# A change to a kernel

A Trainium2 kernel in raw Bass. Each change is traced through the code before it is run; then its result is given, and at the end why.

## The inputs

The reference program's inputs, by name, type and shape:

~~~text
x: float32 [6250, 64]
src: int32 [206250]
dst: int32 [206250]
edge_type_8: int32 [206250]
edge_weight: float32 [206250]
L0_gnn_conv_W: float32 [4, 64, 64]
L0_gnn_conv_b: float32 [4, 64]
L0_gnn_att_W: float32 [4, 1, 128]
L0_gnn_conv_nw: float32 [4, 64]
L0_gnn_conv_nb: float32 [4, 64]
L0_gnn_hid_W: float32 [4, 64, 64]
L0_gnn_hid_b: float32 [4, 64]
L0_gnn_hid_nw: float32 [4, 64]
L0_gnn_hid_nb: float32 [4, 64]
L1_gnn_head_w: float32 [64]
L1_gnn_head_b: float32 [1]
L1_gnn_tail_w: float32 [64]
L1_gnn_tail_b: float32 [1]
L1_gnn_rel_w: float32 [8]
L2_gnn_W1_root: float32 [64, 64]
L2_gnn_W1_rel: float32 [64, 64]
L2_gnn_b1: float32 [64]
L2_gnn_W2_root: float32 [64, 64]
L2_gnn_W2_rel: float32 [64, 64]
L2_gnn_b2: float32 [64]
~~~

## The kernel

This version passes the check below. Parts that the changes do not touch are left out, as marked.

~~~python
from contextlib import ExitStack
import concourse.bass as bass
from concourse import mybir
F32 = mybir.dt.float32
BF16 = mybir.dt.bfloat16
U8 = mybir.dt.uint8
FP8 = mybir.dt.float8e4
I32 = mybir.dt.int32
ALU = mybir.AluOpType
ACT = mybir.ActivationFunctionType
AX = mybir.AxisListType.X
P = 128
N = 6250
F = 64
E = 206250
NB = -(-N // P)
NP = NB * P
LAST = N - (NB - 1) * P
TT = -(-E // P)
TF = 1620
EP = P * TF
LAYERS = 4
NTYPES = 8
CH = 30
NCH = TF // CH
PB = 10
NBK = CH // PB
TC = 108
TR = 124
NR = TT // TR
GR = 4
NQ = 13
AHEAD = 4
WR = 6
RING = NQ * GR
PR = GR // 2
PRING = NQ * PR
NPAIR = TT // 2
GIT = TT // RING
WIN = 2 * P
FMAX = 3.4028234e38
ONE_FP8 = 56.0
TOP = 87.0
CAP = 1.0e38
SATURATED = 6.0e37
LEAST = 1.0e-37
TINY = 1.1754944e-38
DVE_HIGH = 43
ROOF = 3.0e19
EPS = 1e-5
ALL = [(0, NB)]
PARTS = [(0, 12), (12, 24), (24, 36), (36, NB)]
FAR = 1000000
DOWN = 2.0 ** -20
assert TT % RING == 0 and TF % CH == 0 and NR * TR == TT and TF % TC == 0 and NCH % 2 == 0
def gnn(nc, x_in, src, dst, etype, eweight, conv_W, conv_b, att_W, conv_nw, conv_nb, hid_W, hid_b, hid_nw, hid_nb,
        head_w, head_b, tail_w, tail_b, rel_w, W1_root, W1_rel, b1, W2_root, W2_rel, b2, out):
    with ExitStack() as ctx:
        def sb(name, shape, dt=F32):
            return ctx.enter_context(nc.sbuf_tensor(name, shape, dt))
        def sem(name):
            return ctx.enter_context(nc.semaphore(name))
        def dram(name, shape, dt=F32):
            return nc.dram_tensor(name, shape, dt, kind="Internal").ap()
# ... lines 65 to 77 left out
        x_d = [dram(f"x_d{u}", (NP, F)) for u in range(4)]
        rel_d = dram("rel_d", (P, TF))
        pads = [(src_pad, src), (dst_pad, dst), (ety_pad, etype), (ew_pad, eweight)]
        arena = sb("arena", [P, 19845])
        X = sb("X", [P, NB, F])
        V = sb("V", [P, NB, F])
        xT = sb("xT", [P, NP])
        flats = sb("flats", [P, 2, TF])
        cont = sb("cont", [P, TF])
        reset = sb("reset", [P, TF])
# ... lines 88 to 90 left out
        ident = sb("ident", [P, P])
# ... lines 92 to 101 left out
        gath = sb("gath", [P, NB])
        small = sb("small", [P, 6, NB])
# ... lines 104 to 106 left out
        rowc = sb("rowc", [1, 3, P])
# ... lines 108 to 125 left out
        VF = V[:, :, :].rearrange("p j f -> p (j f)")
        SQ = flats[:, :, :].rearrange("p a t -> p (a t)")[:, 0:NB * F].rearrange("p (j f) -> p j f", f=F)
        peF, zF = flats[:, 0, :], flats[:, 1, :]
        junk = VF[:, 1400:1400 + TF]
        relF = reset[:, :]
        def view(at, n, dt=F32):
            v = arena[:, at:at + n]
            return v if dt == F32 else v.bitcast(dt)
        at = 0
        srcFi = view(0, TF, I32)
        dstFi = view(TF, TF, I32)
        lowF = view(2 * TF, TF)
        etyF = view(3 * TF, TF, I32)
        at = 4 * TF
        base_bc = view(at, TT); at += TT
        rows = [view(at + i * NR * P, NR * P) for i in range(3)]; at += 3 * NR * P
        dstT = view(at, TT); at += TT
        srcT = view(at, TT, I32); at += TT
        wT0 = view(at, TT); at += TT
        base_i = arena[0:1, 0:TT].bitcast(I32)
        assert at <= 19845
        oha = arena[:, :].bitcast(U8)[:, 0:TF * NB].rearrange("p (t a) -> p t a", a=NB)
        acc = arena[0:F, 0:NP + WIN]
        at = NP + WIN
        onewin = arena[:, at:at + WR * GR * WIN].rearrange("p (r w) -> p r w", r=WR * GR); at += WR * GR * WIN
        rowbuf = arena[:, at:at + RING * F].rearrange("p (r f) -> p r f", r=RING); at += RING * F
        g_rel = view(at, TT); at += TT
        g_w = view(at, TT); at += TT
        assert at <= 19845
        g_src = cont[:, 0:TT].bitcast(I32)
        g_base = reset[0:1, 0:TT].bitcast(I32)
        exr = VF[:, 0:NR * P]
        dstrows = xT[:, 0:NB * P].bitcast(I32)
        psum = ctx.enter_context(nc.psum_tensor("psum", [P, 8, 512], F32))
        pb = [psum[:, i, :] for i in range(8)]
        tb = [pb[6], pb[7]]
        memz = sem("memz"); padz = sem("padz"); padded = sem("padded"); loaded = sem("loaded")
        consts = sem("consts"); identz = sem("identz")
        low_ready = sem("low_ready"); low_psum = sem("low_psum"); low_copied = sem("low_copied")
        low_stored = sem("low_stored")
        rows_ready = sem("rows_ready"); tr_psum = sem("tr_psum"); tr_copied = sem("tr_copied")
        w_psum = sem("w_psum"); w_copied = sem("w_copied")
        bb_psum = sem("bb_psum"); bb_copied = sem("bb_copied")
        tile_row = sem("tile_row"); drows = sem("drows"); rp_ready = sem("rp_ready"); rp_psum = sem("rp_psum")
# ... lines 170 to 182 left out
        scan_ready = sem("scan_ready"); scan_stored = sem("scan_stored"); ends_gathered = [sem(f"ends_gathered{g}") for g in range(len(PARTS))]
        var_ready = sem("var_ready"); std_ready = sem("std_ready")
        mm_psum = sem("mm_psum"); mm_read = sem("mm_read")
        ex_rows = sem("ex_rows"); g_loaded = sem("g_loaded"); gw_ready = sem("gw_ready")
# ... lines 187 to 193 left out
        at_psum = sem("at_psum"); at_read = sem("at_read")
        NXG = -(-NB // 4)
        NMG = -(-NB // 8)
        ENDS_PER = 16 * NB
        NLOAD = 29
        block = ctx.enter_context(nc.Block())
        def node_dram(a):
            n = (NB - 1) * P
            return a[0:n, :].rearrange("(j p) f -> p j f", p=P), a[n:N, :]
        @block.sync
        def _(sp):
# ... lines 205 to 241 left out
            for tile, pad in zip(rows, (dst_pad, src_pad, ew_pad)):
                v = pad[0:TT * P].rearrange("(c r e) -> r c e", r=TR, e=P)
                dstv = tile[0:TR, :].rearrange("r (c e) -> r c e", e=P)
                sp.dma_start(dstv if pad is ew_pad else dstv.bitcast(I32), v).then_inc(tile_row, 16)
            for c in range(TF // TC):
                sp.wait_ge(low_copied, c + 1)
# ... lines 248 to 252 left out
            with sp.Fori(1, NCH // 2) as i:
                for h in range(2):
                    sp.wait_ge(oh_made, i * 2 + (h - 1))
                    sp.sem_inc(sp_ok, 1)
                    sp.dma_start(onehots[bass.ds(i * 2 + (h - 2), 1)].rearrange("a p e -> (a p) e"), ohb[:, h, :]).then_inc(oh_saved[h], 16)
                    sp.dma_start(bcast[:, h, :], lows[bass.ds(i * 2 + h, 1), :].rearrange("a e -> (a e)").partition_broadcast(P)).then_inc(bc_loaded[h], 16)
            for h in range(2):
                sp.wait_ge(oh_made, NCH - 1 + h)
                sp.dma_start(onehots[NCH - 2 + h], ohb[:, h, :]).then_inc(oh_saved[h], 16)
            sp.wait_ge(rp_copied, 1)
            sp.dma_start(rowptr_d[0:NP].rearrange("(j p) -> j p", p=P), picked[0:NB, 0, :, :].rearrange("j a b -> j (a b)")[:, 0:P]).then_inc(rp_stored, 16)
            sp.dma_start(rowptr_d[NP:NP + 1].unsqueeze(0), ones_row[0:1, 0:1]).then_inc(rp_stored, 16)
            sp.wait_ge(rp_stored, 32)
            sp.dma_start(picked[0:NB, 1, :, :].rearrange("j a b -> j (a b)")[:, 0:P], rowptr_d[1:NP + 1].rearrange("(j p) -> j p", p=P)).then_inc(rp_loaded, 16)
            sp.wait_ge(rel_ready, 1)
            sp.wait_ge(tr_copied, 8)
            sp.wait_ge(w_copied, 4)
            sp.dma_start(relT_d, dstT).then_inc(tile_saved, 16)
            sp.dma_start(srcT_d, srcT).then_inc(tile_saved, 16)
            sp.dma_start(wT_d, wT0).then_inc(tile_saved, 16)
            sp.dma_start(base_d, base_i).then_inc(tile_saved, 16)
            sp.wait_ge(rel_w_ready, 1)
            sp.dma_start(rel_d, reset[:, :]).then_inc(tile_saved, 16)
            sp.wait_ge(heads_zero, 1)
            sp.dma_start(heads_d.rearrange("(p t) a -> p (t a)", t=TF), zF).then_inc(heads_loaded, 16)
            def pick_loads(k):
                for h in range(2):
                    if k == 0:
                        sp.wait_ge(oh_saved[h], 16 * (NCH // 2))
                    else:
                        sp.wait_ge(pick_psum, k * NCH - (1 - h))
                    sp.dma_start(ohb[:, h, :], onehots[h]).then_inc(oh_loaded[h], 16)
                with sp.Fori(1, NCH // 2) as i:
                    for h in range(2):
                        sp.wait_ge(pick_psum, i * 2 + (k * NCH - (1 - h)))
                        sp.sem_inc(sp_ok, 1)
                        sp.dma_start(ohb[:, h, :], onehots[bass.ds(i * 2 + h, 1)].rearrange("a p e -> (a p) e")).then_inc(oh_loaded[h], 16)
            def heads_in(n):
                sp.wait_ge(heads_done, ENDS_PER * (n + 1))
                sp.dma_start(zF, heads_d.rearrange("(p t) a -> p (t a)", t=TF)).then_inc(heads_loaded, 16)
            def scan_out(n, tile):
                sp.wait_ge(scan_ready, n + 1)
                sp.dma_start(scans_d.rearrange("(p t) a -> p (t a)", t=TF), tile).then_inc(scan_stored, 16)
            for k in range(LAYERS):
                pick_loads(k)
                heads_in(k)
                scan_out(k, zF)
            whole, tail = node_dram(x_in)
            sp.wait_ge(x_ready, 2 * LAYERS + 1)
            sp.dma_start(V[:, 0:NB - 1, :], whole).then_inc(x_back, 16)
            sp.dma_start(V[0:LAST, NB - 1, :], tail).then_inc(x_back, 16)
            sp.wait_ge(x_ready, 2 * LAYERS + 2)
            sp.dma_start(relF, rel_d).then_inc(x_back, 16)
            pick_loads(LAYERS)
            heads_in(LAYERS)
            scan_out(LAYERS, zF)
            heads_in(LAYERS + 1)
            scan_out(LAYERS + 1, peF)
            sp.wait_ge(scan_stored, 16 * (LAYERS + 2))
            sp.wait_ge(arena_free, 1)
            sp.dma_start(exr[0:TR, :].rearrange("r (c e) -> r c e", e=P),
                         scans_d[0:TT * P, :].rearrange("(c r e) a -> r c (e a)", r=TR, e=P)).then_inc(ex_rows, 16)
            sp.dma_start(g_rel, relT_d).then_inc(g_loaded, 16)
            sp.wait_ge(ex_rows, 16)
            scan_out(LAYERS + 2, zF)
            sp.dma_start(g_src, srcT_d).then_inc(g_loaded, 16)
            sp.dma_start(g_base, base_d).then_inc(g_loaded, 16)
            for u in range(4):
                sp.wait_ge(x_ready, 2 * LAYERS + 2 + u)
                sp.dma_start(x_d[u].rearrange("(j p) f -> p j f", p=P), X[:, :, :]).then_inc(x_stored, 16)
                if u == 2:
                    sp.dma_start(V[:, :, :], x_d[1].rearrange("(j p) f -> p j f", p=P)).then_inc(x_back, 16)
                if u == 3:
                    sp.dma_start(g_w, wT_d).then_inc(g_loaded, 16)
            sp.wait_ge(x_ready, 2 * LAYERS + 6)
            whole, tail = node_dram(out)
            sp.dma_start(whole, X[:, 0:NB - 1, :]).then_inc(out_stored, 16)
            sp.dma_start(tail, X[0:LAST, NB - 1, :]).then_inc(out_stored, 16)
            sp.wait_ge(out_stored, 32)
        @block.gpsimd
        def _(pool):
            nc.gpsimd.iota(iota_row[:, :], pattern=[[1, WIN]], base=0, channel_multiplier=0,
                           allow_small_or_imprecise_dtypes=True).then_inc(consts, 1)
            nc.gpsimd.iota(iota_col[:, :], pattern=[[0, 1]], base=0, channel_multiplier=1,
                           allow_small_or_imprecise_dtypes=True).then_inc(consts, 1)
            nc.gpsimd.iota(node_id[:, :], pattern=[[P, NB]], base=0, channel_multiplier=1,
                           allow_small_or_imprecise_dtypes=True).then_inc(consts, 1)
            pool.wait_ge(rp_ready, 1)
            for j in range(NB):
                nc.gpsimd.indirect_dma_start(out=dstrows[:, j * P:(j + 1) * P], out_offset=None,
                                             in_=dst_pad.rearrange("(t e) -> t e", e=P),
                                             in_offset=bass.IndirectOffsetOnAxis(ap=starts[:, j:j + 1], axis=0)).then_inc(drows, 16)
            pool.wait_ge(mask_free, 1)
            for a in range(DVE_HIGH, NB):
                nc.gpsimd.tensor_scalar(oha[:, :, a], peF, float(a), None, ALU.is_equal).then_inc(pool_masked, 1)
            def scatter_heads(n):
                pool.wait_ge(spread_ready, n + 1)
                pool.wait_ge(heads_loaded, 16 * (n + 1))
                for j in range(NB):
                    nc.gpsimd.indirect_dma_start(out=heads_d, out_offset=bass.IndirectOffsetOnAxis(ap=starts[:, j:j + 1], axis=0),
                                                 in_=spread[:, j:j + 1], in_offset=None).then_inc(heads_done, 16)
            def gather_ends(n, stored):
                pool.wait_ge(scan_stored, 16 * stored)
                for g, (lo, hi) in enumerate(PARTS):
                    for j in range(lo, hi):
                        nc.gpsimd.indirect_dma_start(out=gath[:, j:j + 1], out_offset=None, in_=scans_d,
                                                     in_offset=bass.IndirectOffsetOnAxis(ap=ends[:, j:j + 1], axis=0)).then_inc(ends_gathered[g], 16)
            for k in range(LAYERS):
                scatter_heads(k)
                gather_ends(k, k + 1)
            scatter_heads(LAYERS)
            gather_ends(LAYERS, LAYERS + 1)
            scatter_heads(LAYERS + 1)
            gather_ends(LAYERS + 1, LAYERS + 3)
            for u in range(4):
                pool.wait_ge(x_stored, 16 * (u + 1))
                with pool.Fori(0, GIT) as i:
                    for h in range(NQ):
                        if h % AHEAD == 0:
                            pool.wait_ge(idx_ready, i * NQ + (u * NQ * GIT + min(h + AHEAD, NQ)))
                            pool.sem_inc(pool_ok, 1)
                        for j in range(GR):
                            nc.gpsimd.indirect_dma_start(out=rowbuf[:, h * GR + j, :], out_offset=None, in_=x_d[u],
                                                         in_offset=bass.IndirectOffsetOnAxis(ap=stage[:, h, j:j + 1], axis=0)).then_inc(landed[h], 16)
        @block.scalar
        def _(act):
            act.wait_ge(memz, 3)
            for c in range(TF // TC):
                act.wait_ge(low_psum, c + 1)
                nc.scalar.copy(VF[0:TC, c * P // 4:(c + 1) * P // 4].bitcast(U8), tb[c % 2][0:TC, 0:P]).then_inc(low_copied, 1)
            for a, (tile, done) in enumerate([(dstT, tr_copied), (srcT, tr_copied), (wT0, w_copied)]):
                for g in range(4):
                    n = min(4, NR - 4 * g) * TR
                    act.wait_ge(tr_psum if a < 2 else w_psum, 4 * a + g + 1 if a < 2 else g + 2)
                    nc.scalar.copy(tile[:, 4 * g * TR:4 * g * TR + n], tb[g % 2][:, 0:n]).then_inc(done, 1)
            for g in range(4):
                act.wait_ge(bb_psum, g + 1)
                nc.scalar.copy(base_bc[:, g * (TT // 4):(g + 1) * (TT // 4)], pb[g][:, 0:TT // 4]).then_inc(bb_copied, 1)
            act.wait_ge(half_ready, 1)
            act.wait_ge(bb_copied, 4)
            for j in range(NB):
                if j >= 1:
                    act.wait_ge(counted, j)
                nc.scalar.activation(xT[:, 0:TT], base_bc, ACT.Sign, bias=gath[:, j:j + 1], scale=-1.0,
                                     accum_out=small[:, 0, j:j + 1]).then_inc(counted, 1)
            def copy_xt(e):
                for g in range(NXG):
                    n = min(4, NB - 4 * g) * P
                    act.wait_ge(xt_psum, e * NXG + g + 1)
                    nc.scalar.copy(xT[0:F, g * 512:g * 512 + n], tb[g % 2][0:F, 0:n]).then_inc(xt_copied, 1)
            norm_parts = [0]
            def root(parts):
                for lo, hi in parts:
                    norm_parts[0] += 1
                    act.wait_ge(square_me, norm_parts[0])
                    nc.scalar.activation(SQ[:, lo:hi, :], V[:, lo:hi, :], ACT.Square, scale=DOWN ** 0.5).then_inc(squared, 1)
                    act.wait_ge(var_ready, norm_parts[0])
                    nc.scalar.activation(small[:, 1, lo:hi], small[:, 0, lo:hi], ACT.Sqrt, bias=epsb[:, 0:1],
                                         scale=1.0 / F).then_inc(std_ready, 1)
            for k in range(LAYERS):
                copy_xt(2 * k)
                act.wait_ge(logit_ready, k + 1)
                nc.scalar.activation(peF, peF, ACT.Exp).then_inc(exp_ready, 1)
                root(PARTS)
                copy_xt(2 * k + 1)
# ... lines 418 to 420 left out
            act.wait_ge(logit_ready, LAYERS + 1)
            nc.scalar.activation(peF, peF, ACT.Exp).then_inc(exp_ready, 1)
            act.wait_ge(arena_free, 1)
            for g in range(4):
                n = min(4, NR - 4 * g) * TR
                act.wait_ge(gw_ready, g + 1)
                nc.scalar.copy(g_w[:, 4 * g * TR:4 * g * TR + n], tb[g % 2][:, 0:n]).then_inc(w_copied, 1)
            act.wait_ge(g_loaded, 48)
            for u in range(4):
                if u in (1, 2):
                    copy_xt(2 * LAYERS + u)
                def stage_part(h, lo):
                    nc.scalar.copy(stage[:, h, :], g_src[:, lo]).then_inc(idx_ready, 1)
                    nc.scalar.copy(edges[:, 0, h, :], g_rel[:, lo]).then_inc(edge_ready, 1)
                    nc.scalar.copy(edges[:, 1, h, :], g_w[:, lo]).then_inc(edge_ready, 1)
                if u == 3:
                    act.wait_ge(g_loaded, 64)
                for h in range(NQ):
                    if u:
                        act.wait_ge(sum_psum, u * NPAIR - (NQ - 1 - h) * PR)
                    stage_part(h, slice(h * GR, (h + 1) * GR))
                with act.Fori(1, GIT) as i:
                    for h in range(NQ):
                        act.wait_ge(sum_psum, i * PRING + (u * NPAIR - (NQ - 1 - h) * PR))
                        stage_part(h, bass.ds(i * RING + h * GR, GR))
                if u != 1:
                    root(ALL)
        @block.tensor
        def _(pe):
# ... lines 450 to 468 left out
            for a in range(3):
                for g in range(4):
                    if a or g >= 2:
                        n = 4 * a + g - 1
                        pe.wait_ge(tr_copied, min(n, 8))
                        if n > 8:
                            pe.wait_ge(w_copied, n - 8)
                    for c in range(4 * g, min(4 * g + 4, NR)):
                        mm = nc.tensor.transpose(tb[g % 2][:, (c - 4 * g) * TR:(c - 4 * g + 1) * TR],
                                                 rows[a][0:TR, c * P:(c + 1) * P], ident[0:TR, 0:TR])
                    mm.then_inc(tr_psum if a < 2 else w_psum, 1)
                if a == 0:
                    pe.wait_ge(tr_copied, 4)
                    for g in range(4):
                        nc.tensor.matmul(pb[g][:, 0:TT // 4], ones_row[0:1, :], dstT[0:1, g * (TT // 4):(g + 1) * (TT // 4)],
                                         start=True, stop=True).then_inc(bb_psum, 1)
            pe.wait_ge(w_copied, 4)
            pe.wait_ge(rp_ready, 2)
            nc.tensor.transpose(tb[0][0:NB, 0:P], small[:, 2, :], ident[:, :]).then_inc(rp_psum, 1)
            pe.wait_ge(rp_loaded, 16)
            nc.tensor.transpose(tb[1][:, 0:NB], picked[0:NB, 1, :, :].rearrange("j a b -> j (a b)")[:, 0:P],
                                ident[0:NB, 0:NB]).then_inc(en_psum, 1)
            pe.wait_ge(last_ready, 1)
            nc.tensor.transpose(tb[0][0:1, 0:P], lastc[:, :], ident[:, :]).then_inc(row_psum, 1)
            pe.wait_ge(idx_ready_n, 1)
            def transpose_x(e):
                pe.wait_ge(x_ready, e + 1 if e < 2 * LAYERS else e + 2)
                for g in range(NXG):
                    if e or g >= 2:
                        pe.wait_ge(xt_copied, e * NXG + g - 1)
                    for j in range(4 * g, min(4 * g + 4, NB)):
                        mm = nc.tensor.transpose(tb[g % 2][0:F, (j - 4 * g) * P:(j - 4 * g + 1) * P], X[:, j, :], ident[:, :])
                    mm.then_inc(xt_psum, 1)
                pe.wait_ge(xt_copied, (e + 1) * NXG)
            def scalars(k):
                for j in range(NB):
                    mm = nc.tensor.matmul(pb[0][:, 2 * j:2 * j + 2], xT[0:F + 1, j * P:(j + 1) * P], uv[:, k, :],
                                          start=True, stop=True)
                mm.then_inc(pq_psum, 1)
            def pick(k):
                pe.wait_ge(table_ready, k + 1)
                def chunk(h):
                    for b in range(NBK):
                        for t in range(PB):
                            c = (b * PB + t) * P
                            for r in range(3):
                                mm = nc.tensor.matmul(pb[h * NBK + b][:, t * NB:(t + 1) * NB], ohb[:, h, c:c + P].bitcast(FP8),
                                                      table[:, r, :], start=(r == 0), stop=(r == 2))
                    mm.then_inc(pick_psum, 1)
                for h in range(2):
                    pe.wait_ge(oh_loaded[h], 16 * (k * (NCH // 2) + 1))
                    if k:
                        pe.wait_ge(pick_read, k * NCH - 1 + h)
                    chunk(h)
                with pe.Fori(1, NCH // 2) as i:
                    for h in range(2):
                        pe.wait_ge(oh_loaded[h], i * 16 + 16 * (k * (NCH // 2) + 1))
                        pe.wait_ge(pick_read, i * 2 + (k * NCH - 1 + h))
                        pe.sem_inc(pe_ok, 1)
                        chunk(h)
            def carries(n):
                pe.wait_ge(last_ready, n + 2)
                nc.tensor.transpose(tb[0][0:1, 0:P], lastc[:, :], ident[:, :]).then_inc(row_psum, 1)
                pe.wait_ge(crow_ready, n + 1)
                nc.tensor.transpose(tb[1][:, 0:1], row_b[0:1, 0:P], ident[0:1, 0:1]).then_inc(col_psum, 1)
            def products(n, weights, more=None):
                for g in range(NMG):
                    if g >= 6:
                        pe.wait_ge(mm_read, n * NMG + g - 5)
                    for j in range(8 * g, min(8 * g + 8, NB)):
                        o = pb[g % 6][:, (j - 8 * g) * F:(j - 8 * g + 1) * F]
                        mm = nc.tensor.matmul(o, xT[0:F + 1, j * P:(j + 1) * P], weights, start=True, stop=more is None)
                        if more is not None:
                            mm = nc.tensor.matmul(o, acc[:, j * P:(j + 1) * P], more, start=False, stop=True)
                    mm.then_inc(mm_psum, 1)
            for k in range(LAYERS):
                transpose_x(2 * k)
                scalars(k)
                pick(k)
                carries(2 * k)
                carries(2 * k + 1)
                transpose_x(2 * k + 1)
                products(k, hidT[:, k, :])
            transpose_x(2 * LAYERS)
            scalars(LAYERS)
            pick(LAYERS)
            for n in range(4):
                if n == 3:
                    pe.wait_ge(ex_rows, 16)
                    for g in range(4):
                        if g >= 2:
                            pe.wait_ge(w_copied, 4 + g - 1)
                        for c in range(4 * g, min(4 * g + 4, NR)):
                            mm = nc.tensor.transpose(tb[g % 2][:, (c - 4 * g) * TR:(c - 4 * g + 1) * TR],
                                                     exr[0:TR, c * P:(c + 1) * P], ident[0:TR, 0:TR])
                        mm.then_inc(gw_ready, 1)
                    pe.wait_ge(w_copied, 8)
                carries(2 * LAYERS + n)
            def sums(u):
                def part(h, turns, parts):
                    pe.wait_ge(landed[h], turns)
                    pe.wait_ge(win_ready, parts)
                    for j in range(PR):
                        for s in range(2):
                            w = (h % WR) * GR + 2 * j + s
                            mm = nc.tensor.matmul(pb[(h * PR + j) % 8][0:F, 0:WIN], rowbuf[:, h * GR + 2 * j + s, :], onewin[:, w, :],
                                                  start=(s == 0), stop=(s == 1))
                        mm.then_inc(sum_psum, 1)
                with pe.Fori(0, GIT) as i:
                    for h in range(NQ):
                        part(h, i * (16 * GR) + 16 * GR * (u * GIT + 1), i * NQ + (u * GIT * NQ + h + 1))
            def acc_rows(n):
                pe.wait_ge(added, (4 if n else 1) * NPAIR)
                for g in range(NMG):
                    if g >= 6:
                        pe.wait_ge(at_read, n * NMG + g - 5)
                    for j in range(8 * g, min(8 * g + 8, NB)):
                        mm = nc.tensor.transpose(pb[g % 6][:, (j - 8 * g) * F:(j - 8 * g + 1) * F], acc[:, j * P:(j + 1) * P],
                                                 ident[0:F, 0:F])
                    mm.then_inc(at_psum, 1)
            for u in range(4):
                if u in (1, 2):
                    transpose_x(2 * LAYERS + u)
                sums(u)
                if u == 0:
                    acc_rows(0)
                elif u == 3:
                    acc_rows(1)
                else:
                    pe.wait_ge(added, (u + 1) * NPAIR)
                    products(LAYERS + u - 1, rootT[:, u - 1, :], relsT[:, u - 1, :])
        @block.vector
        def _(dve):
            count = [0]
            def link(ins):
                count[0] += 1
                ins.then_inc(link_done, 1)
                dve.wait_ge(link_done, count[0])
# ... lines 607 to 612 left out
            dve.wait_ge(consts, 3)
            nc.vector.tensor_scalar(ident[:, :], iota_row[:, 0:P], iota_col[:, 0:1], None, ALU.is_equal).then_inc(identz, 2)
            dve.wait_ge(loaded, 16 * NLOAD)
            link(nc.vector.tensor_scalar(junk.bitcast(I32), srcFi, 127, None, ALU.bitwise_and))
# ... lines 617 to 630 left out
            for a in range(2):
                nc.vector.tensor_copy(rows[a][0:TR, :], rows[a][0:TR, :].bitcast(I32)).then_inc(rows_ready, 1)
            nc.vector.tensor_scalar(gath[:, :], node_id[:, :], 0.5, None, ALU.subtract).then_inc(half_ready, 1)
            def columns(h):
                nc.vector.tensor_scalar(ohb[:, h, :], bcast[:, h, :], iota_col[:, 0:1], ONE_FP8, ALU.is_equal,
                                        ALU.mult).then_inc(oh_made, 1)
            for h in range(2):
                dve.wait_ge(bc_loaded[h], 16)
# ... lines 639 to 647 left out
            dve.wait_ge(padded, 160)
            nc.vector.tensor_copy(starts[:, :], small[:, 1, :]).then_inc(rp_ready, 1)
            dve.wait_ge(tr_copied, 4)
            link(nc.vector.tensor_copy(base_i, dstT[0:1, :]))
# ... lines 652 to 661 left out
            link(nc.vector.tensor_tensor(small[:, 2, :], small[:, 2, :], small[:, 3, :], ALU.add))
            nc.vector.tensor_copy(starts[:, :], small[:, 2, :]).then_inc(rp_ready, 1)
            dve.wait_ge(rp_psum, 1)
            nc.vector.tensor_copy(picked[0:NB, 0, :, :].rearrange("j a b -> j (a b)")[:, 0:P], tb[0][0:NB, 0:P]).then_inc(rp_copied, 1)
# ... lines 666 to 693 left out
            def bc(v, lo, hi):
                return v[:, lo:hi].unsqueeze(2).to_broadcast([P, hi - lo, F])
# ... lines 696 to 711 left out
            def rmsnorm(l, which, lo, hi):
                scale_rows(lo, hi)
                w = norms[:, which, l, :].unsqueeze(1).to_broadcast([P, hi - lo, F])
                b = norms[:, which + 1, l, :].unsqueeze(1).to_broadcast([P, hi - lo, F])
                v = V[:, lo:hi, :]
                link(nc.vector.tensor_tensor(v, v, bc(small[:, 3, :], lo, hi), ALU.mult))
                link(nc.vector.tensor_tensor(v, v, w, ALU.mult))
                ins = nc.vector.tensor_tensor(X[:, lo:hi, :], v, b, ALU.add)
                if hi == NB:
                    ins.then_inc(x_ready, 1)
                else:
                    link(ins)
            def layernorm():
                link(nc.vector.tensor_reduce(small[:, 4, :], V[:, :, :], AX, ALU.add))
                link(nc.vector.tensor_scalar(small[:, 4, :], small[:, 4, :], 1.0 / F, None, ALU.mult))
                link(nc.vector.tensor_tensor(V[:, :, :], V[:, :, :], bc(small[:, 4, :], 0, NB), ALU.subtract))
                scale_rows(0, NB)
                nc.vector.tensor_tensor(X[:, :, :], V[:, :, :], bc(small[:, 3, :], 0, NB), ALU.mult).then_inc(x_ready, 1)
            def pick(k):
                dve.wait_ge(pq_psum, k + 1)
                link(nc.vector.tensor_copy(pqs[:, :, :], pb[0][:, 0:2 * NB].rearrange("p (j c) -> p j c", c=2)))
                nc.vector.tensor_copy(spread[:, :], pqs[:, :, 1]).then_inc(spread_ready, 1)
                link(nc.vector.tensor_copy(table[:, 0, :], pqs[:, :, 0]))
                link(nc.vector.tensor_tensor(rest[:, 0, :], pqs[:, :, 0], table[:, 0, :], ALU.subtract))
                link(nc.vector.tensor_copy(table[:, 1, :], rest[:, 0, :]))
                link(nc.vector.tensor_tensor(rest[:, 1, :], rest[:, 0, :], table[:, 1, :], ALU.subtract))
                nc.vector.tensor_copy(table[:, 2, :], rest[:, 1, :]).then_inc(table_ready, 1)
                base = k * NCH
                with dve.Fori(0, NCH // 2) as i:
                    for h in range(2):
                        t = i * (2 * CH) + h * CH
                        dve.wait_ge(pick_psum, i * 2 + (base + h + 1))
                        banks = psum[:, h * NBK:(h + 1) * NBK, 0:PB * NB].rearrange("p b (t a) -> p b t a", a=NB)
                        nc.vector.tensor_tensor(picked[:, h, :, :].rearrange("p (b t) a -> p b t a", t=PB), banks,
                                                oha[:, bass.ds(t, CH), :].rearrange("p (b t) a -> p b t a", t=PB),
                                                ALU.mult).then_inc(pick_read, 1)
                        dve.wait_ge(pick_read, i * 2 + (base + h + 1))
                        dve.sem_inc(dve_ok, 1)
                        nc.vector.tensor_reduce(peF[:, bass.ds(t, CH)], picked[:, h, :, :], AX, ALU.add).then_inc(pick_sum, 1)
                dve.wait_ge(pick_sum, base + NCH)
            def scan(n, tile, data, factors, row, op0, op1, first):
                link(nc.vector.tensor_tensor_scan(junk, factors, data, first, op0, op1))
                nc.vector.tensor_copy(lastc[:, :], junk[:, TF - 1:TF]).then_inc(last_ready, 1)
                dve.wait_ge(row_psum, n + 2)
                link(nc.vector.tensor_copy(row_a[:, :], tb[0][0:1, 0:P]))
                link(nc.vector.memset(row_b[:, 0:1], first))
                nc.vector.tensor_tensor_scan(row_b[:, 1:P + 1], row, row_a[:, :], first, op0, op1).then_inc(crow_ready, 1)
                dve.wait_ge(col_psum, n + 1)
                link(nc.vector.tensor_copy(carry[:, :], tb[1][:, 0:1]))
                return nc.vector.tensor_tensor_scan(tile, factors, data, carry[:, 0:1], op0, op1)
            def spread_heads(n, event):
                dve.wait_ge(heads_loaded, 16 * (event + 2))
                link(scan(n, zF, zF, cont[:, :], rowc[:, 0, :], ALU.mult, ALU.add, 0.0))
            def all_ends(times):
                for g, (lo, hi) in enumerate(PARTS):
                    dve.wait_ge(ends_gathered[g], 16 * (hi - lo) * times)
            for k in range(LAYERS):
# ... lines 769 to 771 left out
                link(nc.vector.scalar_tensor_tensor(peF, peF, 0.2, peF, ALU.mult, ALU.max))
                nc.vector.tensor_scalar(peF, peF, TOP, None, ALU.min).then_inc(logit_ready, 1)
                dve.wait_ge(exp_ready, k + 1)
                link(nc.vector.scalar_tensor_tensor(peF, peF, TINY, peF, ALU.is_ge, ALU.mult))
                scan(2 * k + 1, zF, peF, reset[:, :], rowc[:, 1, :], ALU.min, ALU.add, 0.0).then_inc(scan_ready, 1)
                for g, (lo, hi) in enumerate(PARTS):
                    dve.wait_ge(ends_gathered[g], 16 * (hi - lo) * (k + 1))
# ... lines 779 to 787 left out
                for g in range(NMG):
                    lo, hi = 8 * g, min(8 * g + 8, NB)
                    dve.wait_ge(mm_psum, k * NMG + g + 1)
                    ins = nc.vector.scalar_tensor_tensor(V[:, lo:hi, :], pb[g % 6][:, 0:(hi - lo) * F].rearrange("p (j f) -> p j f", f=F),
                                                         0.0, X[:, lo:hi, :], ALU.max, ALU.add)
                    ins.then_inc(mm_read, 1)
                dve.wait_ge(mm_read, (k + 1) * NMG)
                rmsnorm(k, 2, 0, NB)
            dve.wait_ge(x_back, 32)
            link(nc.vector.tensor_tensor(V[:, :, :], V[:, :, :], X[:, :, :], ALU.add))
            layernorm()
            pick(LAYERS)
            nc.vector.memset(row_a[:, :], 0.0).then_inc(arena_free, 1)
            spread_heads(2 * LAYERS, LAYERS)
            dve.wait_ge(x_back, 48)
            link(nc.vector.tensor_tensor(peF, peF, zF, ALU.add))
            link(nc.vector.tensor_tensor(peF, peF, relF, ALU.add))
            link(nc.vector.tensor_scalar(reset[:, :], cont[:, :], 1.0, CAP, ALU.subtract, ALU.mult))
            scan(2 * LAYERS + 1, zF, peF, reset[:, :], rowc[:, 2, :], ALU.add, ALU.max, -CAP).then_inc(scan_ready, 1)
            all_ends(LAYERS + 1)
            nc.vector.tensor_copy(spread[:, :], gath[:, :]).then_inc(spread_ready, 1)
            spread_heads(2 * LAYERS + 2, LAYERS + 1)
            link(nc.vector.tensor_tensor(peF, peF, zF, ALU.subtract))
            nc.vector.tensor_scalar(peF, peF, 0.0, None, ALU.min).then_inc(logit_ready, 1)
            dve.wait_ge(exp_ready, LAYERS + 1)
            nc.vector.memset(row_a[:, :], 0.0).then_inc(scan_ready, 1)
            link(nc.vector.tensor_scalar(reset[:, :], cont[:, :], CAP, None, ALU.mult))
            dve.wait_ge(gw_ready, 4)
            scan(2 * LAYERS + 3, zF, peF, reset[:, :], rowc[:, 1, :], ALU.min, ALU.add, 0.0).then_inc(scan_ready, 1)
            all_ends(LAYERS + 2)
            link(nc.vector.reciprocal(small[:, 5, :], gath[:, :]))
            def sums(u, weighted):
                link(nc.vector.memset(acc, 0.0))
                def windows(h, parts):
                    dve.wait_ge(edge_ready, parts)
                    for j in range(GR):
                        ins = nc.vector.tensor_scalar(onewin[:, (h % WR) * GR + j, :], iota_row[:, :], edges[:, 0, h, j:j + 1],
                                                      edges[:, 1, h, j:j + 1] if weighted else None, ALU.is_equal,
                                                      *([ALU.mult] if weighted else []))
                    ins.then_inc(win_ready, 1)
                def add_part(h, t0, count):
                    for j in range(PR):
                        first = nc.vector.value_load(g_base[0:1, bass.ds(t0 + 2 * j, 1)], min_val=0, max_val=N - 1)
                        dve.wait_ge(sum_psum, count + (j + 1))
                        win = acc[:, bass.ds(first, WIN)]
                        nc.vector.tensor_tensor(win, pb[(h * PR + j) % 8][0:F, 0:WIN], win, ALU.add).then_inc(added, 1)
                        dve.wait_ge(added, count + (j + 1))
                with dve.Fori(0, GIT) as i:
                    for h in range(-1, NQ):
                        if h + 1 < NQ:
                            windows(h + 1, i * (2 * NQ) + 2 * (u * GIT * NQ + h + 2))
                        if h >= 0:
                            add_part(h, i * RING + h * GR, i * PRING + (u * NPAIR + h * PR))
                dve.wait_ge(added, (u + 1) * NPAIR)
            dve.wait_ge(g_loaded, 48)
            dve.wait_ge(w_copied, 8)
            sums(0, True)
            def from_acc(n, scale):
                for g in range(NMG):
                    lo, hi = 8 * g, min(8 * g + 8, NB)
                    dve.wait_ge(at_psum, n * NMG + g + 1)
                    p = pb[g % 6][:, 0:(hi - lo) * F].rearrange("p (j f) -> p j f", f=F)
                    if scale:
                        nc.vector.tensor_tensor(V[:, lo:hi, :], p, small[:, 5, lo:hi].unsqueeze(2).to_broadcast([P, hi - lo, F]),
                                                ALU.mult).then_inc(at_read, 1)
                    else:
                        nc.vector.tensor_tensor(V[:, lo:hi, :], p, X[:, lo:hi, :], ALU.add).then_inc(at_read, 1)
                dve.wait_ge(at_read, (n + 1) * NMG)
                if scale:
                    link(nc.vector.tensor_tensor(V[:, :, :], V[:, :, :], X[:, :, :], ALU.add))
            from_acc(0, True)
            layernorm()
            for u in (1, 2):
                sums(u, False)
                if u == 2:
                    dve.wait_ge(x_back, 64)
                for g in range(NMG):
                    lo, hi = 8 * g, min(8 * g + 8, NB)
                    dve.wait_ge(mm_psum, (LAYERS + u - 1) * NMG + g + 1)
                    p = pb[g % 6][:, 0:(hi - lo) * F].rearrange("p (j f) -> p j f", f=F)
                    if u == 1:
                        nc.vector.tensor_scalar(X[:, lo:hi, :], p, 0.0, None, ALU.max).then_inc(mm_read, 1)
                    else:
                        nc.vector.scalar_tensor_tensor(V[:, lo:hi, :], p, 0.0, V[:, lo:hi, :], ALU.max, ALU.add).then_inc(mm_read, 1)
                dve.wait_ge(mm_read, (LAYERS + u) * NMG)
                if u == 1:
                    nc.vector.memset(row_a[:, :], 0.0).then_inc(x_ready, 1)
# ... lines 875 to 879 left out
_INS = ['x', 'src', 'dst', 'edge_type_8', 'edge_weight', 'L0_gnn_conv_W', 'L0_gnn_conv_b', 'L0_gnn_att_W', 'L0_gnn_conv_nw',
# ... lines 881 to 883 left out
def kernel(**inputs):
# ... lines 885 to 890 left out
    for name in _INS:
        a = _np.ascontiguousarray(inputs[name])
        arrays[f"in_{name}_dram"] = a
        args.append(nc.dram_tensor(f"in_{name}_dram", a.shape, _mybir.dt.from_np(a.dtype), kind="ExternalInput").ap())
    args.append(nc.dram_tensor("out_dram", (N, F), _mybir.dt.float32, kind="ExternalOutput").ap())
# ... lines 896 to 899 left out
~~~

## The check

Each version is built for the chip and then run in the instruction-level simulator with its race detector on. The run must end, and the outputs must be finite and agree with the reference within bounds. A version can fail by a data race, a semaphore race, a deadlock, NaN or inf, wrong values, a read of memory that it has not written, or a refusal by the build. The simulator fills memory that was never written with NaN and refuses most reads of bytes that still belong to an earlier tile.

## Change 1, to the kernel above

~~~diff
--- before.py
+++ after.py
@@ -145,10 +145,10 @@
         base_i = arena[0:1, 0:TT].bitcast(I32)
         assert at <= 19845
         oha = arena[:, :].bitcast(U8)[:, 0:TF * NB].rearrange("p (t a) -> p t a", a=NB)
-        acc = arena[0:F, 0:NP + WIN]
+        acc = arena[0:F + 1, 0:NP + WIN]
         at = NP + WIN
         onewin = arena[:, at:at + WR * GR * WIN].rearrange("p (r w) -> p r w", r=WR * GR); at += WR * GR * WIN
-        rowbuf = arena[:, at:at + RING * F].rearrange("p (r f) -> p r f", r=RING); at += RING * F
+        rowbuf = arena[:, at:at + RING * (F + 1)].rearrange("p (r f) -> p r f", r=RING); at += RING * (F + 1)
         g_rel = view(at, TT); at += TT
         g_w = view(at, TT); at += TT
         assert at <= 19845
@@ -314,7 +314,6 @@
                          scans_d[0:TT * P, :].rearrange("(c r e) a -> r c (e a)", r=TR, e=P)).then_inc(ex_rows, 16)
             sp.dma_start(g_rel, relT_d).then_inc(g_loaded, 16)
             sp.wait_ge(ex_rows, 16)
-            scan_out(LAYERS + 2, zF)
             sp.dma_start(g_src, srcT_d).then_inc(g_loaded, 16)
             sp.dma_start(g_base, base_d).then_inc(g_loaded, 16)
             for u in range(4):
@@ -363,7 +362,6 @@
             scatter_heads(LAYERS)
             gather_ends(LAYERS, LAYERS + 1)
             scatter_heads(LAYERS + 1)
-            gather_ends(LAYERS + 1, LAYERS + 3)
             for u in range(4):
                 pool.wait_ge(x_stored, 16 * (u + 1))
                 with pool.Fori(0, GIT) as i:
@@ -372,7 +370,7 @@
                             pool.wait_ge(idx_ready, i * NQ + (u * NQ * GIT + min(h + AHEAD, NQ)))
                             pool.sem_inc(pool_ok, 1)
                         for j in range(GR):
-                            nc.gpsimd.indirect_dma_start(out=rowbuf[:, h * GR + j, :], out_offset=None, in_=x_d[u],
+                            nc.gpsimd.indirect_dma_start(out=rowbuf[:, h * GR + j, 0:F], out_offset=None, in_=x_d[u],
                                                          in_offset=bass.IndirectOffsetOnAxis(ap=stage[:, h, j:j + 1], axis=0)).then_inc(landed[h], 16)
         @block.scalar
         def _(act):
@@ -539,7 +537,7 @@
                         o = pb[g % 6][:, (j - 8 * g) * F:(j - 8 * g + 1) * F]
                         mm = nc.tensor.matmul(o, xT[0:F + 1, j * P:(j + 1) * P], weights, start=True, stop=more is None)
                         if more is not None:
-                            mm = nc.tensor.matmul(o, acc[:, j * P:(j + 1) * P], more, start=False, stop=True)
+                            mm = nc.tensor.matmul(o, acc[0:F, j * P:(j + 1) * P], more, start=False, stop=True)
                     mm.then_inc(mm_psum, 1)
             for k in range(LAYERS):
                 transpose_x(2 * k)
@@ -552,26 +550,26 @@
             transpose_x(2 * LAYERS)
             scalars(LAYERS)
             pick(LAYERS)
-            for n in range(4):
-                if n == 3:
-                    pe.wait_ge(ex_rows, 16)
-                    for g in range(4):
-                        if g >= 2:
-                            pe.wait_ge(w_copied, 4 + g - 1)
-                        for c in range(4 * g, min(4 * g + 4, NR)):
-                            mm = nc.tensor.transpose(tb[g % 2][:, (c - 4 * g) * TR:(c - 4 * g + 1) * TR],
-                                                     exr[0:TR, c * P:(c + 1) * P], ident[0:TR, 0:TR])
-                        mm.then_inc(gw_ready, 1)
-                    pe.wait_ge(w_copied, 8)
+            for n in range(3):
                 carries(2 * LAYERS + n)
+            pe.wait_ge(ex_rows, 16)
+            for g in range(4):
+                if g >= 2:
+                    pe.wait_ge(w_copied, 4 + g - 1)
+                for c in range(4 * g, min(4 * g + 4, NR)):
+                    mm = nc.tensor.transpose(tb[g % 2][:, (c - 4 * g) * TR:(c - 4 * g + 1) * TR], exr[0:TR, c * P:(c + 1) * P],
+                                             ident[0:TR, 0:TR])
+                mm.then_inc(gw_ready, 1)
+            pe.wait_ge(w_copied, 8)
             def sums(u):
+                M = F + 1 if u == 0 else F
                 def part(h, turns, parts):
                     pe.wait_ge(landed[h], turns)
                     pe.wait_ge(win_ready, parts)
                     for j in range(PR):
                         for s in range(2):
                             w = (h % WR) * GR + 2 * j + s
-                            mm = nc.tensor.matmul(pb[(h * PR + j) % 8][0:F, 0:WIN], rowbuf[:, h * GR + 2 * j + s, :], onewin[:, w, :],
+                            mm = nc.tensor.matmul(pb[(h * PR + j) % 8][0:M, 0:WIN], rowbuf[:, h * GR + 2 * j + s, 0:M], onewin[:, w, :],
                                                   start=(s == 0), stop=(s == 1))
                         mm.then_inc(sum_psum, 1)
                 with pe.Fori(0, GIT) as i:
@@ -579,12 +577,13 @@
                         part(h, i * (16 * GR) + 16 * GR * (u * GIT + 1), i * NQ + (u * GIT * NQ + h + 1))
             def acc_rows(n):
                 pe.wait_ge(added, (4 if n else 1) * NPAIR)
-                for g in range(NMG):
+                M = F + 1 if n == 0 else F
+                for g in range(NB // 7):
                     if g >= 6:
-                        pe.wait_ge(at_read, n * NMG + g - 5)
-                    for j in range(8 * g, min(8 * g + 8, NB)):
-                        mm = nc.tensor.transpose(pb[g % 6][:, (j - 8 * g) * F:(j - 8 * g + 1) * F], acc[:, j * P:(j + 1) * P],
-                                                 ident[0:F, 0:F])
+                        pe.wait_ge(at_read, n * (NB // 7) + g - 5)
+                    for j in range(7):
+                        mm = nc.tensor.transpose(pb[g % 6][:, j * M:(j + 1) * M], acc[0:M, (7 * g + j) * P:(7 * g + j + 1) * P],
+                                                 ident[0:M, 0:M])
                     mm.then_inc(at_psum, 1)
             for u in range(4):
                 if u in (1, 2):
@@ -811,13 +810,10 @@
             nc.vector.tensor_scalar(peF, peF, 0.0, None, ALU.min).then_inc(logit_ready, 1)
             dve.wait_ge(exp_ready, LAYERS + 1)
             nc.vector.memset(row_a[:, :], 0.0).then_inc(scan_ready, 1)
-            link(nc.vector.tensor_scalar(reset[:, :], cont[:, :], CAP, None, ALU.mult))
-            dve.wait_ge(gw_ready, 4)
-            scan(2 * LAYERS + 3, zF, peF, reset[:, :], rowc[:, 1, :], ALU.min, ALU.add, 0.0).then_inc(scan_ready, 1)
-            all_ends(LAYERS + 2)
-            link(nc.vector.reciprocal(small[:, 5, :], gath[:, :]))
+            link(nc.vector.memset(rowbuf[:, :, F:F + 1], 1.0))
             def sums(u, weighted):
                 link(nc.vector.memset(acc, 0.0))
+                M = F + 1 if u == 0 else F
                 def windows(h, parts):
                     dve.wait_ge(edge_ready, parts)
                     for j in range(GR):
@@ -829,8 +825,8 @@
                     for j in range(PR):
                         first = nc.vector.value_load(g_base[0:1, bass.ds(t0 + 2 * j, 1)], min_val=0, max_val=N - 1)
                         dve.wait_ge(sum_psum, count + (j + 1))
-                        win = acc[:, bass.ds(first, WIN)]
-                        nc.vector.tensor_tensor(win, pb[(h * PR + j) % 8][0:F, 0:WIN], win, ALU.add).then_inc(added, 1)
+                        win = acc[0:M, bass.ds(first, WIN)]
+                        nc.vector.tensor_tensor(win, pb[(h * PR + j) % 8][0:M, 0:WIN], win, ALU.add).then_inc(added, 1)
                         dve.wait_ge(added, count + (j + 1))
                 with dve.Fori(0, GIT) as i:
                     for h in range(-1, NQ):
@@ -843,16 +839,17 @@
             dve.wait_ge(w_copied, 8)
             sums(0, True)
             def from_acc(n, scale):
-                for g in range(NMG):
-                    lo, hi = 8 * g, min(8 * g + 8, NB)
-                    dve.wait_ge(at_psum, n * NMG + g + 1)
-                    p = pb[g % 6][:, 0:(hi - lo) * F].rearrange("p (j f) -> p j f", f=F)
+                M = F + 1 if scale else F
+                for g in range(NB // 7):
+                    lo, hi = 7 * g, 7 * g + 7
+                    dve.wait_ge(at_psum, n * (NB // 7) + g + 1)
+                    p = pb[g % 6][:, 0:7 * M].rearrange("p (j f) -> p j f", f=M)
                     if scale:
-                        nc.vector.tensor_tensor(V[:, lo:hi, :], p, small[:, 5, lo:hi].unsqueeze(2).to_broadcast([P, hi - lo, F]),
-                                                ALU.mult).then_inc(at_read, 1)
+                        link(nc.vector.reciprocal(small[:, 5, lo:hi], p[:, :, F]))
+                        nc.vector.tensor_tensor(V[:, lo:hi, :], p[:, :, 0:F], bc(small[:, 5, :], lo, hi), ALU.mult).then_inc(at_read, 1)
                     else:
                         nc.vector.tensor_tensor(V[:, lo:hi, :], p, X[:, lo:hi, :], ALU.add).then_inc(at_read, 1)
-                dve.wait_ge(at_read, (n + 1) * NMG)
+                dve.wait_ge(at_read, (n + 1) * (NB // 7))
                 if scale:
                     link(nc.vector.tensor_tensor(V[:, :, :], V[:, :, :], X[:, :, :], ALU.add))
             from_acc(0, True)
~~~

### Trace

1. Hunks in order.
 - `acc` grows from 64 to 65 partitions; each `rowbuf` slot grows from 64 to 65 columns; `g_rel` and `g_w` shift by 52 columns.
 - SP drops `scan_out(LAYERS + 2, zF)` (`scan_ready`, `scan_stored`).
 - Pool drops the last `gather_ends` (`gath`, `ends_gathered`).
 - Gathers write `rowbuf[..., 0:F]`.
 - `products` reads `acc[0:F]`.
 - PE does three final `carries` instead of four, then the `exr` transposes; `sums(0)` uses M=65; `acc_rows` makes 7 groups of 7 blocks.
 - DVE drops the denominator scan, `all_ends(LAYERS + 2)` and the reciprocal of `gath`, and adds a memset of column F of `rowbuf`.
 - `add_part` works on `acc[0:M]`.
 - `from_acc` takes the reciprocal from PSUM column F into `small[:, 5]`.

2. Space. `acc` takes 6272+256 = 6528 columns. `onewin` takes 6·4·256 = 6144, reaching 12672. `rowbuf` takes 52·65 = 3380, reaching 16052. `g_rel` and `g_w` add 1612 each, reaching 19276. That is within 19845, so `assert at <= 19845` holds, and no allocation grows because these are views of `arena`.

3. Do the removed waits on SP leave `cont` or `reset` unprotected? `g_src` overwrites `cont` and `g_base` overwrites `reset`. `scan_out(LAYERS + 2)` used to hold them until `scan_ready` 7. What remains is `sp.wait_ge(scan_stored, 16 * (LAYERS + 2))`, fed by a store that waits for `scan_ready` 6. That sixth increment is the `row_a` memset, issued after the linked `spread_heads(2 * LAYERS + 2, ...)`, which is the last reader of `cont`. `reset` was last read by scan 2L+1, whose completion increments `scan_ready` to 5. The line that rebuilt `reset` from `cont` is gone. Closed.

4. Is `exr` (`VF[:, 0:1664]`) overwritten early, now that `dve.wait_ge(gw_ready, 4)` is gone? The scan that wrote `junk` (1400 to 3020) went with it. The next printed write to V is in `from_acc`, after `dve.wait_ge(w_copied, 8)`; those ACT copies follow all four `gw_ready` increments. Closed.

5. Carries and scans. The DVE scans after the layers are 2L, 2L+1 and 2L+2; PE runs n = 0, 1, 2. The counts `last_ready` n+2 and `crow_ready` n+1 match. The `exr` transposes into banks 6 and 7 follow `ex_rows`, which follows `scan_ready` 6, after DVE's linked reads of `tb[0]` and `tb[1]`. `w_copied` goes 4 to 8, and the g=2 and g=3 waits are 5 and 6. `sums(0)` reuses banks 6 and 7 only after `pe.wait_ge(w_copied, 8)`. No hang and no bank conflict here.

6. Pool. After `scatter_heads(LAYERS + 1)` it waits for `x_stored` 16, then `idx_ready` 4. ACT raises `idx_ready` only after `arena_free`, `gw_ready` 4 and `g_loaded` 48. `arena_free` comes after `pick(LAYERS)` has waited for every `pick_sum`, so the `oha` bytes are no longer needed when a gather writes `rowbuf`.

7. Who writes the ones column? `link(nc.vector.memset(rowbuf[:, :, F:F + 1], 1.0))` is a strided fp32 write of 52 elements per partition. Can a gather race with it? Gathers write columns 0 to 63 of a slot and the memset writes column 64, so the bytes are disjoint. PE reads column 64 after `win_ready`, which DVE raises after the linked memset. Later gathers leave the column alone. Closed.

8. Matmuls of `sums(0)`: K=128, M=65, 256 output columns (1 KiB, one bank), with start on s=0 and stop on s=1. The output starts at partition 0. DVE adds PSUM `[0:65]` to SBUF `acc[0:65]`, one PSUM input, and the memset has zeroed all 65 partitions. Legal by the PSUM rules in the Trainium skill's page on the Partial Sum Buffer.

9. `acc_rows`/`from_acc`: NB // 7 = 7 groups and 7·7 = 49 blocks, all covered. The bank holds 7·65 = 455 fp32, within 512. For n=0, g=6 reuses bank 0 after `at_read` 1; for n=1 it waits for 7+0+1 = 8. DVE waits for `at_psum` 1..7 and then 8..14, ending at `at_read` 7 and 14. `at_read` sits on the multiply, which follows the linked reciprocal, so bank g is not overwritten before either read. `p[:, :, F]` is a [128, 7] read of stride 65, and `small[:, 5, lo:hi]` is linked before its read. Counts and shapes close.

10. What value is in column F? Row 64 of `acc` is the sum of edge weight × 1 per destination, i.e. the softmax denominator. For a real node with incoming edges it is the sum of exponentials and is positive. The test left is a column with no edge at all.

11. Last group, g=6: lo=42, hi=49, block 48, nodes 6144 to 6271. N=6250, so LAST = 106 and partitions 106 to 127 are 22 padding nodes. Which edges could add to `acc[64, 6250:6272]`? A real edge has a destination below 6250. The edges beyond E number 1612·128−206250 = 86; how their destinations are padded is left out. If they carry `FAR`, their one-hot rows are zero; if they all carry a single index, at most one padding node receives weight. On either filling, other padding columns receive only zeros from the window adds and keep the value of `nc.vector.memset(acc, 0.0)`.

12. Did the previous code meet the same zero? It took `reciprocal(small[:, 5, :], gath[:, :])`, with `gath` read from a running scan at `ends`. That is an edge position even for an empty node, so its value is not the per-node sum itself. The new line reads the per-node sum directly. No maximum, added epsilon or select stands between `p[:, :, F]` and the reciprocal.

13. Follow it. `link(nc.vector.reciprocal(small[:, 5, lo:hi], p[:, :, F]))` at g=6 takes 1/0 = inf on padding partitions of block 48. The next line multiplies `p[:, :, 0:F]`, also 0 there, by inf and writes NaN to V at those rows. `V + X` keeps it, and `layernorm` reduces over all 128 partitions' rows, so X carries NaN there. `x_d[1]` is stored whole, padding included.

14. Does it reach an output? The output DMA takes only `X[0:LAST, NB - 1, :]`, and most steps are row-wise. However, `transpose_x(2 * LAYERS + 1)` sends the whole of block 48 through the PE against `ident`. If that is evaluated as a product, NaN × 0 spreads over nodes 6144 to 6249. If it is a pure move, the NaN stays in the padding rows. The Trainium skill's TensorE page describes the transpose as a matmul in transpose mode with identity, and does not settle NaN handling. Either way inf and NaN are produced on the way.

15. Weighing. Synchronisation, counts, space and operand legality close. The remaining fault does not depend on schedule: the denominator of padding nodes is an unguarded zero, giving inf at the reciprocal and NaN at the following multiply. The forecast is a non-finite value on the way, first at group 6 of `from_acc(0, True)`. The residual chance of passing rests on only the 6250 real rows being examined with the transpose moving values unchanged.

Verdict before the run: it produces NaN or inf (chance of passing: 20 in 100).

### Result

The version produced NaN or inf.

~~~text
NonfiniteError: small has 1408 nonfinite elements, 2.455357142857143%
~~~

## Trying a fix

Steps 11 to 13 found this fault. The count ties to it: 1408 is 22 padding partitions of block 48 times 64 broadcast columns, and 2.455 per cent is 1408 of 128·7·64 elements read from `small` by the multiply. The repair needs a positive floor before the reciprocal.

~~~diff
--- before.py
+++ after.py
@@ -846,5 +846,6 @@
                     p = pb[g % 6][:, 0:7 * M].rearrange("p (j f) -> p j f", f=M)
                     if scale:
-                        link(nc.vector.reciprocal(small[:, 5, lo:hi], p[:, :, F]))
+                        link(nc.vector.tensor_scalar(small[:, 5, lo:hi], p[:, :, F], LEAST, None, ALU.max))
+                        link(nc.vector.reciprocal(small[:, 5, lo:hi], small[:, 5, lo:hi]))
                         nc.vector.tensor_tensor(V[:, lo:hi, :], p[:, :, 0:F], bc(small[:, 5, :], lo, hi), ALU.mult).then_inc(at_read, 1)
                     else:
~~~

A zero denominator becomes `LEAST`, its reciprocal is about 1e37 and finite, and the zero sums of the padding rows stay zero. Real denominators lie far above the floor and keep their values. Both instructions are linked, and the PSUM read still precedes the `at_read` increment, so the bank is held. No space is added. The residual risk is a second fault in the later rounds or in left-out lines that the stop hid; that risk looks small. Chance of passing: 88 in 100.

The patched version passed the check.

The run confirms that the floor cures the fault on this check's inputs, with no later fault behind it; the patched version was not run on a chip. The patch keeps the whole change and gives up only one more linked instruction in each of the seven groups. That real denominators stay far above `LEAST` was not tested on its own. The printed lines of the patched version hold no other reciprocal.

## Why change 1 failed

The rule that decides the case comes from the check and the message: no non-finite value may be read on the way by an instruction such as the multiply, even in rows that are never output. Before the change the reciprocal took `gath`, read from a running scan at `ends`, not a sum that is zero for an empty node; the lines that fill `ends` are partly left out.

Chip (not run): padding rows are not output, but block 48 goes through the PE transpose, so harm is unclear.

The trace in hindsight. The forecast was right, by the right cause. Steps 11 to 13 decided it, and they hold.

The count in the message bears on step 11's doubt: likely all 22 padding columns stayed zero and the padding edges add nothing to them. Step 11 rested on left-out padding lines, and step 12 on left-out lines for `ends`. Step 14's question of NaN in the transpose stays open: the failing run stopped earlier, and the patched version makes no such NaN.

To carry over. When a per-node denominator is moved from a scan read at an edge position to a directly accumulated sum, check its value before the reciprocal on every node that may have no edge, padding nodes up to NP included, because rows that are never output still count as non-finite on the way.
